# A change to a kernel

A Trainium2 kernel in raw Bass. Each change is traced through the code before it is run; then its result is given, and at the end why.

## The inputs

The reference program's inputs, by name, type and shape:

~~~text
L0_attn_x: float32 [16, 256, 128]
L0_attn_phazor_init_re: float32 [128]
L0_attn_phazor_init_im: float32 [128]
L0_attn_phazor_angle: float32 [128]
L0_attn_ln_minus_ln_phazor_abs: float32 [128]
L0_attn_last_conv_re: float32 [128]
L0_attn_last_conv_im: float32 [128]
L0_attn_ln_phazor_scale: float32 [128]
L0_ffn_router: float32 [128, 8]
L0_ffn_experts_gate: float32 [8, 128, 64]
L0_ffn_experts_up: float32 [8, 128, 64]
L0_ffn_experts_down: float32 [8, 64, 128]
L0_ffn_shared_gate: float32 [128, 128]
L0_ffn_shared_up: float32 [128, 128]
L0_ffn_shared_down: float32 [128, 128]
L1_attn_gamma: float32 [128]
L1_attn_w_q: float32 [128, 1024]
L1_attn_w_kv: float32 [128, 2048]
L1_attn_null_kv: float32 [16, 4, 64]
L1_attn_q_scale: float32 [64]
L1_attn_k_scale: float32 [64]
L1_attn_w_out: float32 [1024, 128]
L1_ffn_router_w: float32 [128, 4]
L1_ffn_router_b: float32 [4]
L1_ffn_load_balancer: float32 [4]
L1_ffn_sw_w1: float32 [128, 512]
L1_ffn_sw_w3: float32 [128, 512]
L1_ffn_sw_w2: float32 [512, 128]
L1_ffn_me_eq_w: float32 [128, 128]
L1_ffn_me_eq_b: float32 [128]
L1_ffn_me_wv: float32 [128, 128]
L1_ffn_me_bv: float32 [128]
L1_ffn_me_wo: float32 [128, 128]
L1_ffn_me_bo: float32 [128]
L1_ffn_me_c1w: float32 [128, 256]
L1_ffn_me_c1b: float32 [256]
L1_ffn_me_c2w: float32 [256, 128]
L1_ffn_me_c2b: float32 [128]
L1_ffn_ce_syn_w: float32 [128, 128]
L1_ffn_ce_syn_b: float32 [128]
L1_ffn_ce_wv: float32 [128, 128]
L1_ffn_ce_bv: float32 [128]
L1_ffn_ce_wo: float32 [128, 128]
L1_ffn_ce_bo: float32 [128]
L1_ffn_ce_n1g: float32 [128]
L1_ffn_ce_n1b: float32 [128]
L1_ffn_ce_f1w: float32 [128, 256]
L1_ffn_ce_f1b: float32 [256]
L1_ffn_ce_f2w: float32 [256, 128]
L1_ffn_ce_f2b: float32 [128]
L1_ffn_ce_n2g: float32 [128]
L1_ffn_ce_n2b: float32 [128]
L1_ffn_ce_gen_w: float32 [128, 128]
L1_ffn_ce_gen_b: float32 [128]
L1_ffn_ml_w1: float32 [128, 512]
L1_ffn_ml_b1: float32 [512]
L1_ffn_ml_w2: float32 [512, 128]
L1_ffn_ml_b2: float32 [128]
~~~

## The kernel

This version passes the check below. Parts that the changes do not touch are left out, as marked.

~~~python
from contextlib import ExitStack
import numpy as np
from concourse import mybir
F32 = mybir.dt.float32
F32R = mybir.dt.float32r
I32 = mybir.dt.int32
U32 = mybir.dt.uint32
ALU = mybir.AluOpType
ACT = mybir.ActivationFunctionType
AX_X = mybir.AxisListType.X
P = 128
EPS = 1e-5
TWO_PI = 6.283185307179586
ROUND = 12582912.0
ORDER = """
f_stats a_ss.0.0 a_m.0 f_apply a_ss.0.1 a_m.1 a_null a_u.0.0 f_turn a_ss.1.0 f_route a_u.0.1 f_ce f_sw.0 f_me.0
# ... lines 17 to 29 stand in the diff
e_stats s_phase e_apply s_conv e_turn1 e_scan s_w0 e_sum l_turn2 s_alibi l_res s_scale s_raw s_turn l_norm
l_turn3 l_route l_pick l_exp l_coef l_cT s_fold1 l_g.0 s_pad s_fold2 l_hg.0 s_v2 l_u.0 s_fold3 l_c.0 s_fold4
l_hu.0 l_g.1 l_g.2 l_hc.0 l_hg.1 s_bias l_u.1 l_c.1 l_hu.1 l_hc.1 E_stats l_c.2 l_hg.2 l_u.2 l_hu.2 l_hg.3 l_g.3
l_u.3 E_apply l_hc.2 s_split l_c.3 l_hu.3 l_g.4 l_hc.3 l_hg.4 l_u.4 l_hu.4 E_turn1 E_scan l_down.0 l_down.1
l_down.2 l_down.3 l_dstats l_end l_astats E_sum l_aapply l_xl l_x
# ... lines 35 to 37 left out
        self.sem, self.per = sem, per
    def at(self, g, n=None):
        return g * self.per + (self.per if n is None else n)
class Norm:
    def __init__(self, sb, signal, name, more=0, twice=False):
# ... lines 43 to 48 left out
        self.scale, self.add = (1.0 + EPS, EPS * EPS) if twice else (1.0, EPS)
def program(nc, a, out):
    x = a["L0_attn_x"]
    B, L, D = x.shape
    SEQ = 2
    G = B // SEQ
    T = SEQ * L // P
    N = T * P
    H, DH, NULLS = 16, 64, 2
# ... lines 58 to 60 left out
    I1 = a["L1_ffn_sw_w1"].shape[1]
    J1 = I1 // P
    E1 = a["L1_ffn_router_w"].shape[1]
    assert D == P and L == 2 * P and T == 4 and N == 512 and E0 == 8 and G >= 4
# ... lines 65 to 70 stand in the diff
            return ctx.enter_context(nc.sbuf_tensor(name, shape, dt))
        def sem(name):
            return ctx.enter_context(nc.semaphore(name))
        def signal(name, per):
            return Signal(sem(name), per)
        bank = [ctx.enter_context(nc.psum_tensor(f"bank{i}", [P, 512], F32)) for i in range(8)]
# ... lines 77 to 84 left out
        causal = sb("causal", [P, P])
# ... lines 86 to 88 left out
        part_no = sb("part_no", [P, 1])
        cos_t = sb("cos_t", [P, L + 1])
        sin_t = sb("sin_t", [P, L + 1])
        conv_a = sb("conv_a", [P, L])
        conv_b = sb("conv_b", [P, L])
        conv_c = sb("conv_c", [P, L])
# ... lines 95 to 102 stand in the diff
        w0_gate = split_weight("w0_gate", HID0 + P)
        w0_up = split_weight("w0_up", HID0 + P)
        w0_down = sb("w0_down", [P, J0 + 1, P])
        w_q = split_weight("w_q", H * DH)
        w_kv = split_weight("w_kv", 2 * H * DH)
        w_out = sb("w_out", [P, H * DH // P, P])
        w_nk = split_weight("w_nk", H * NULLS)
        w_nv = sb("w_nv", [H * NULLS, P])
# ... lines 111 to 155 left out
        coef0 = sb("coef0", [LOW + E0, N], F32R)
        coef0T = Split(coef0[0:E0, :], coef0[LOW:LOW + E0, :])
        square = sb("square", [P, 4, 512])
# ... lines 159 to 161 left out
        qT = sb("qT", [P, 8, N])
        kT = sb("kT", [P, 8, N])
        val = sb("val", [P, T, H, DH + 1])
        null_s = sb("null_s", [P, T, H, NULLS])
        null_p = sb("null_p", [P, T, H, NULLS])
        null_sum = sb("null_sum", [P, T, H])
        denom = sb("denom", [P, T])
        recip = sb("recip", [P, T, H])
        mixed = sb("mixed", [P, T, H * DH])
        logit1 = sb("logit1", [P, T, 8])
        top1 = sb("top1", [P, T, 8])
        idx1 = sb("idx1", [P, T, 8], U32)
        idf1 = sb("idf1", [P, T, 2])
        gap1 = sb("gap1", [P, T])
        wt1 = sb("wt1", [P, T, 2])
# ... lines 177 to 184 stand in the diff
        hid_relu = [mixed_flat[:, 6 + j, :] for j in range(2)]
        hid_ml = [square[:, j, :] for j in range(4)]
        null_pT = tanh1[0:H * NULLS, :]
        mix_bias = ce_rows[:]
        ce_res = x4[:]
        outT = qT
        vlist = ["angle", "lnabs", "scale", "init_re", "init_im", "last_re", "last_im", "decay", "z",
# ... lines 192 to 215 left out
        time = kT[:, 0, 0:L + 1]
        phase = kT[:, 1, 0:L + 1]
        turns = kT[:, 2, 0:L + 1]
        frac = kT[:, 3, 0:L + 1]
        rpow = kT[:, 4, 0:L + 1]
        part_a = kT[:, 5, 0:L + 1]
        part_b = kT[:, 6, 0:L + 1]
        wT = [kT[:, 7, 128 * i:128 * i + 128] for i in range(4)] + [qT[:, 7, 128 * i:128 * i + 128] for i in range(3)]
        wqT = qT[:, 0:2, :].rearrange("p a (c n) -> p (a c) n", n=P)
        colb = [qT[:, 2, 128 * i:128 * i + 128] for i in range(3)]
        row_tmp = [qT[:, 3, 128 * i:128 * i + 128] for i in range(4)]
        lb_row = qT[:, 4, 0:8]
        w0_gate_raw = unit_flat[:, 0:HID0 + P]
        w0_up_raw = unit_flat[:, HID0 + P:2 * (HID0 + P)]
        w0_router_raw = unit_flat[:, 2 * (HID0 + P):2 * (HID0 + P) + E0]
# ... lines 231 to 237 stand in the diff
        loaded3 = sem("loaded3")
        made = sem("made")
        pool_made = sem("pool_made")
        act_made = sem("act_made")
# ... lines 242 to 271 left out
        def use(kind, t=0, k=0):
# ... lines 273 to 278 left out
        l_pick = signal("l_pick", 10 + 2 * T)
        l_coefd = signal("l_coefd", 1)
        l_exp = signal("l_exp", 1)
        l_g = signal("l_g", J0 + 1)
        l_u = signal("l_u", J0 + 1)
        l_c = signal("l_c", J0)
        l_tanh = signal("l_tanh", J0 + 1)
        l_hg = signal("l_hg", J0 + 1)
        l_hu = signal("l_hu", J0 + 1)
        l_hc = signal("l_hc", J0)
        l_down = signal("l_down", T)
# ... lines 290 to 294 left out
        a_took = signal("a_took", USES)
        a_nulls = signal("a_nulls", 1)
        a_nullc = signal("a_nullc", 4)
        a_nexp = signal("a_nexp", 1)
        a_sq = signal("a_sq", 4 * T)
# ... lines 300 to 306 stand in the diff
        a_mix = signal("a_mix", 3 * H)
        a_pn = signal("a_pn", 1)
        a_oT = signal("a_ot", 9)
        a_oc = signal("a_oc", 9)
        a_out = signal("a_out", 1)
# ... lines 312 to 322 left out
        f_ml = signal("f_ml", J1)
# ... lines 324 to 334 left out
        def rows3(ap):
            return ap.rearrange("p (t d) -> p t d", t=T)
# ... lines 337 to 359 left out
        columns = lambda v: v.rearrange("(c p) -> p c", p=P)
        row = lambda v, n=P: v.partition_broadcast(n)
# ... lines 362 to 393 left out
        def _(sp):
# ... lines 395 to 416 left out
            ):
                sp.dma_start(dst, src).then_inc(loaded1, 16)
            for dst, src in loads[0::2]:
                sp.dma_start(dst, src, allow_slow_non_contiguous=True).then_inc(loaded2, 16)
# ... lines 421 to 430 left out
        def _(pool):
# ... lines 432 to 479 left out
            def conv_gains(g):
                for k, w in enumerate((conv_a, conv_b)):
                    pool.wait_ge(l_conv.sem, l_conv.at(g, 3 + k))
                    pool.tensor_tensor(conv[:, k, :].rearrange("p (s t) -> p s t", s=SEQ),
                                       conv[:, 2 + k, :].rearrange("p (s t) -> p s t", s=SEQ),
                                       w[:].unsqueeze(1).to_broadcast([P, SEQ, L]), ALU.mult).then_inc(l_gain.sem, 1)
            def keep_x2(g):
                if not first(g):
                    pool.wait_ge(n_o.steps.sem, n_o.steps.at(g - 1))
                pool.wait_ge(n_d.steps.sem, n_d.steps.at(g))
                pool.sem_inc(pool_passed, 1)
                pool.tensor_copy(x2[:], x2n[:]).then_inc(a_kept.sem, 1)
# ... lines 492 to 501 stand in the diff
                pool.tensor_tensor(ce_res, ce_rows[:], row_g1[:].unsqueeze(1).to_broadcast([P, T, D]), ALU.mult).then_inc(f_res.sem, 1)
                pool.wait_ge(f_res.sem, f_res.at(g, 1))
                pool.tensor_tensor(ce_res, ce_res, row_res[:].unsqueeze(1).to_broadcast([P, T, D]), ALU.add).then_inc(f_res.sem, 1)
            def weigh_biases(g):
# ... lines 506 to 508 left out
                for e in range(1, E1):
                    if e == E1 - 1:
                        pool.wait_ge(f_bias.sem, f_bias.at(g, e))
                    pool.tensor_tensor(terms[e - 1], row_out[:, e, :].unsqueeze(1).to_broadcast([P, T, D]),
                                       pick1[:, 0, :, e:e + 1].to_broadcast([P, T, D]), ALU.mult).then_inc(f_bias.sem, 1)
                    if e > 1:
                        pool.wait_ge(f_bias.sem, f_bias.at(g, 2 * e - 2))
                        pool.tensor_tensor(mix_bias, mix_bias, terms[e - 1], ALU.add).then_inc(f_bias.sem, 1)
            plan(pool, {
                "s_scale": null_norms,
                "e_stats": root(n_x), "e_scan": conv_gains, "l_turn2": root(n_y), "l_res": root(n_l), "l_dstats": root(n_d),
                "l_astats": root(n_a), "a_keep": keep_x2, "a_ss": norms, "a_scores": mask, "a_o": root(n_o),
                "f_stats": root(n_m), "f_ce": root(n_c), "f_ce_apply": ce_residual2, "f_ce2": root(n_c2),
                "f_bias": weigh_biases, "f_end_stats": root(n_f),
            })
        @block.scalar
        def _(act):
# ... lines 526 to 539 left out
            for dst, src in loads[1::2]:
                act.dma_start(dst, src, allow_slow_non_contiguous=True).then_inc(loaded3, 16)
# ... lines 542 to 566 left out
            def exps0(g):
                act.wait_ge(l_pick.sem, l_pick.at(g, 2 + 2 * T))
                act.activation(exp0[:], exp0[:], ACT.Exp).then_inc(l_exp.sem, 1)
# ... lines 570 to 572 left out
            def tanh_l(g, j):
                act.wait_ge(l_g.sem, l_g.at(g, j + 1))
                if j:
                    act.wait_ge(l_hg.sem, l_hg.at(g, j))
                act.activation(tanh0, bank[4][:], ACT.Tanh, scale=0.5).then_inc(l_tanh.sem, 1)
# ... lines 578 to 580 left out
            def projected(g, t):
                ahead = 4 if t == 1 else 2
                for k in range(4):
# ... lines 584 to 593 left out
                    act.activation(square[:, k, :], unit[:, t % 2, k, :], ACT.Square).then_inc(a_sq.sem, 1)
            def flat(g, t):
                for k in range(4):
                    n = use("t", t, k)
                    act.wait_ge(a_put.sem, a_put.at(g, n + 1))
                    dst = (kT, kT, qT, qT)[k][:, 4 * (k % 2):4 * (k % 2) + 4, t * P:(t + 1) * P]
                    src = bank[n % 3][:].rearrange("p (c n) -> p c n", n=P)
                    if k < 2:
                        act.activation(dst, src, ACT.Copy).then_inc(a_took.sem, 1)
                    else:
                        act.activation(dst, src, ACT.Copy, scale=qk_scale[:]).then_inc(a_took.sem, 1)
            def values(g, t):
                for k in range(2):
                    n = use("v", t, k)
                    act.wait_ge(a_put.sem, a_put.at(g, n + 1))
                    act.activation(val[:, t, 8 * k:8 * k + 8, 0:DH], bank[n % 3][:].rearrange("p (h d) -> p h d", d=DH),
                                   ACT.Copy).then_inc(a_took.sem, 1)
# ... lines 611 to 625 stand in the diff
                    act.activation(outT[:, c, :], bank[7 if c < 7 else 0][:], ACT.Copy).then_inc(a_oc.sem, 1)
                else:
                    act.activation(null_pT, bank[1][0:H * NULLS, :], ACT.Copy).then_inc(a_oc.sem, 1)
            def f_apply(g):
                act.wait_ge(f_turned.sem, f_turned.at(g))
                act.activation(xmT[:], bank[4][:], ACT.Copy).then_inc(f_cols.sem, 1)
            def f_route(g):
                act.wait_ge(f_pick.sem, f_pick.at(g, 2 + 2 * T))
                act.activation(gap1[:], gap1[:], ACT.Tanh, scale=0.5).then_inc(f_gap.sem, 1)
            def f_sw(g, j):
                act.wait_ge(f_gu.sem, f_gu.at(g, j + 1))
                act.activation(tanh1[:], bank[4][:], ACT.Tanh, scale=0.5).then_inc(f_tanh.sem, 1)
            def f_me_(g, j):
                act.wait_ge(f_me.sem, f_me.at(g, j + 1))
                act.activation(hid_me[j], bank[7][:], ACT.Gelu, bias=b_me[:, j:j + 1]).then_inc(f_meg.sem, 1)
            def f_ml_(g, j):
                act.wait_ge(f_ml.sem, f_ml.at(g, j + 1))
                if j == 0 and not (known(g) and g == G - 1):
                    act.wait_ge(a_ss.sem, a_ss.at(g + 1))
                act.activation(hid_ml[j], bank[4 + j % 2][:], ACT.Gelu, bias=b_ml[:, j:j + 1]).then_inc(f_mlg.sem, 1)
# ... lines 646 to 648 left out
            def f_relu_(g, j):
                act.wait_ge(f_r.sem, f_r.at(g, j + 1))
                act.activation(hid_relu[j], bank[6 + j][:], ACT.Relu, bias=b_f1[:, j:j + 1]).then_inc(f_relu.sem, 1)
# ... lines 652 to 663 left out
        def _(dve):
            n = [0]
            def link(i):
                n[0] += 1
                i.then_inc(made, 1)
                dve.wait_ge(made, n[0])
# ... lines 670 to 673 left out
            def s_phase():
# ... lines 675 to 678 left out
                link(V.tensor_tensor(col["theta"], col["angle"], col["scale"], ALU.mult))
                dve.wait_ge(pool_made, POOL_MADE)
                link(V.tensor_scalar(phase, time, col["theta"], 1.0 / TWO_PI, ALU.mult, ALU.mult))
                for shift, dst in ((0.0, part_a), (0.25, part_b)):
                    link(V.tensor_scalar(frac, phase, shift, None, ALU.add))
                    link(V.tensor_scalar(turns, frac, ROUND, None, ALU.add))
                    link(V.tensor_scalar(turns, turns, -ROUND, None, ALU.add))
                    link(V.tensor_tensor(frac, frac, turns, ALU.subtract))
                    link(V.tensor_scalar(dst, frac, 0.4999999, -0.4999999, ALU.min, ALU.max))
                dve.sem_inc(phase_made, 1)
            def s_conv():
                dve.wait_ge(act_made, 5)
                link(V.tensor_scalar(col["gate"], col["r"], -1.0, 1.0, ALU.mult, ALU.add))
# ... lines 692 to 696 left out
                link(V.scalar_tensor_tensor(out=part_b[:, 0:L], in0=s0, scalar=col["init_re"], in1=part_b[:, 0:L], op0=ALU.mult, op1=ALU.add))
# ... lines 698 to 702 left out
                link(V.tensor_scalar(conv_c[:], part_a[:, 0:L], col["gate"], None, ALU.mult))
                dr = decay_row[:].rearrange("p (s t) -> p s t", s=SEQ)
                link(V.tensor_scalar(dr, time[:, 0:L].unsqueeze(1).to_broadcast([P, SEQ, L]), 0.0, col["r"], ALU.mult, ALU.add))
                link(V.memset(dr[:, :, 0:1], 0.0))
# ... lines 707 to 717 stand in the diff
                for w, full in ((w0_router, w0_router_raw), (w0_gate, w0_gate_raw), (w0_up, w0_up_raw)):
                    split(w, full)
                link(V.tensor_copy(sel[:], sel_f))
                link(V.tensor_scalar(coef0[:], sel_f, 0.0, None, ALU.mult))
                dve.sem_inc(w0_made, 1)
            def s_scale():
# ... lines 724 to 729 left out
                link(V.tensor_tensor(b1_router[:, 0:E1], b1_router[:, 0:E1], lb_row[:, 0:E1], ALU.add))
                link(V.tensor_tensor(qs_row, qs_row, ks_row, ALU.mult))
                link(V.tensor_tensor(nk_sq, nk_rows, nk_rows, ALU.mult))
                link(V.tensor_reduce(nk_ss[:, 0:1], nk_sq, AX_X, ALU.add))
                link(V.tensor_scalar(nk_ss[:, 0:1], nk_ss[:, 0:1], 1e-24, None, ALU.max))
                dve.sem_inc(nk_summed, 1)
            def s_raw():
                link(V.tensor_scalar(par_i[:], par_i[:], 1, 1, ALU.logical_shift_right, ALU.bitwise_and))
                link(V.tensor_copy(par[:, 1:2], par_i[:, 0:1]))
                link(V.tensor_scalar(par[:, 0:1], par[:, 1:2], -1.0, 1.0, ALU.mult, ALU.add))
# ... lines 740 to 775 left out
            def stats(norm, g, tile):
# ... lines 777 to 784 left out
                V.tensor_scalar(norm.var[:], norm.mv[:, :, 1], norm.scale, norm.add, ALU.mult, ALU.add).then_inc(s.sem, 1)
# ... lines 786 to 790 left out
            def add_residual(norm, g, dst, normed, res):
                dve.wait_ge(norm.steps.sem, norm.steps.at(g, 13))
                V.tensor_tensor(dst[:], normed[:], res[:], ALU.add).then_inc(norm.steps.sem, 1)
            def e_stats(g):
                dve.wait_ge(x_loaded.sem, x_loaded.at(g))
                stats(n_x, g, lambda t: xin[:, t, :])
            def e_apply(g):
                apply(n_x, g, xn, lambda t: xin[:, t, :])
            def e_scan(g):
                dve.wait_ge(l_turned.sem, l_turned.at(g, 1))
                for k, w in enumerate((cos_t, sin_t)):
                    V.tensor_tensor(conv[:, k, :].rearrange("p (s t) -> p s t", s=SEQ),
                                    bank[7][:].rearrange("p (s t) -> p s t", s=SEQ),
                                    w[:, 0:L].unsqueeze(1).to_broadcast([P, SEQ, L]), ALU.mult).then_inc(l_conv.sem, 1)
                for k in range(2):
                    dve.wait_ge(l_conv.sem, l_conv.at(g, 1 + k))
                    V.tensor_tensor_scan(conv[:, 2 + k, :], decay_row[:], conv[:, k, :], 0.0, ALU.mult, ALU.add).then_inc(l_conv.sem, 1)
            def e_sum(g):
                dve.wait_ge(l_gain.sem, l_gain.at(g))
                V.tensor_tensor(conv[:, 0, :], conv[:, 0, :], conv[:, 1, :], ALU.add).then_inc(l_conv.sem, 1)
                dve.wait_ge(l_conv.sem, l_conv.at(g, 5))
                V.tensor_tensor(conv[:, 0, :].rearrange("p (s t) -> p s t", s=SEQ),
                                conv[:, 0, :].rearrange("p (s t) -> p s t", s=SEQ),
                                conv_c[:].unsqueeze(1).to_broadcast([P, SEQ, L]), ALU.add).then_inc(l_conv.sem, 1)
# ... lines 815 to 829 left out
            def l_cT(g):
# ... lines 831 to 835 left out
            def l_route(g):
# ... lines 837 to 839 left out
            def l_pick_(g):
# ... lines 841 to 849 left out
                V.tensor_tensor(exp0[:], top0[:], top0[:, :, 0:1].to_broadcast([P, T, 8]), ALU.subtract).then_inc(s.sem, 1)
            def l_coef(g):
# ... lines 852 to 855 left out
                dve.wait_ge(l_exp.sem, l_exp.at(g))
                V.tensor_reduce(sum0[:], exp0[:], AX_X, ALU.add).then_inc(s.sem, 1)
                dve.wait_ge(s.sem, s.at(g, k + 2))
                V.reciprocal(sum0[:], sum0[:]).then_inc(s.sem, 1)
                for j in range(2):
                    V.tensor_tensor(pick0[:, j, :, :], expert_no[:], idf0[:, :, j:j + 1].to_broadcast([P, T, 8]), ALU.is_equal).then_inc(s.sem, 1)
                dve.wait_ge(s.sem, s.at(g, k + 3))
                V.tensor_tensor(prob0[:], exp0[:, :, 0:2], sum0[:].unsqueeze(2).to_broadcast([P, T, 2]), ALU.mult).then_inc(s.sem, 1)
                dve.wait_ge(s.sem, s.at(g, k + 6))
                for j in range(2):
                    V.tensor_tensor(pick0[:, j, :, :], pick0[:, j, :, :], prob0[:, :, j:j + 1].to_broadcast([P, T, 8]), ALU.mult).then_inc(s.sem, 1)
                dve.wait_ge(s.sem, s.at(g, k + 8))
                V.tensor_tensor(pick0[:, 0, :, :], pick0[:, 0, :, :], pick0[:, 1, :, :], ALU.add).then_inc(l_coefd.sem, 1)
            def l_hg_(g, j):
                dve.wait_ge(l_tanh.sem, l_tanh.at(g, j + 1))
                V.scalar_tensor_tensor(out=hid0[:, j, :], in0=tanh0, scalar=1.0, in1=bank[4][:], op0=ALU.add, op1=ALU.mult).then_inc(l_hg.sem, 1)
            def l_hu_(g, j):
                dve.wait_ge(l_u.sem, l_u.at(g, j + 1))
                dve.wait_ge(l_hg.sem, l_hg.at(g, j + 1))
                V.tensor_tensor(hid0[:, j, :], hid0[:, j, :], bank[5][:], ALU.mult).then_inc(l_hu.sem, 1)
            def l_hc_(g, j):
                dve.wait_ge(l_c.sem, l_c.at(g, j + 1))
                dve.wait_ge(l_hu.sem, l_hu.at(g, j + 1))
                V.tensor_tensor(hid0[:, j, :], hid0[:, j, :], bank[6][:], ALU.mult).then_inc(l_hc.sem, 1)
            def l_down_(g):
                dve.wait_ge(l_down.sem, l_down.at(g))
                stats(n_d, g, lambda t: bank[4][:, t * P:(t + 1) * P])
            def l_end(g):
# ... lines 884 to 892 left out
            def a_null(g):
                dve.wait_ge(a_nulls.sem, a_nulls.at(g))
                V.tensor_copy(null_s[:], bank[3][:, 0:T * H * NULLS].rearrange("p (t h n) -> p t h n", h=H, n=NULLS)).then_inc(a_nullc.sem, 1)
            def a_sums(g, t, k):
# ... lines 897 to 902 left out
                V.tensor_reduce(sumsq[:, t % 2, k, :], square[:, 2 * k:2 * k + 2, :].rearrange("p j (h d) -> p (j h) d", d=DH),
                                AX_X, ALU.add).then_inc(s.sem, 1)
                dve.wait_ge(s.sem, s.at(g, 4 * t + 2 * k + 1))
                V.tensor_scalar(sumsq[:, t % 2, k, :], sumsq[:, t % 2, k, :], 1e-24, None, ALU.max).then_inc(s.sem, 1)
            def a_units(g, t, k):
# ... lines 908 to 910 left out
                V.tensor_tensor(raw, raw, rnorm[:, k, t, :].unsqueeze(2).to_broadcast([P, H, DH]), ALU.mult).then_inc(a_unit.sem, 1)
            def a_nexp_(g):
                dve.wait_ge(a_nullc.sem, a_nullc.at(g, 1))
                V.tensor_tensor(null_s[:], null_s[:], rnorm[:, 1, :, :].unsqueeze(3).to_broadcast([P, T, H, NULLS]), ALU.mult).then_inc(a_nullc.sem, 1)
                dve.wait_ge(a_nullc.sem, a_nullc.at(g, 2))
                V.scalar_tensor_tensor(out=null_s[:].rearrange("p t h n -> p (t h n)"), in0=null_s[:].rearrange("p t h n -> p (t h n)"),
                                       scalar=8.0, in1=bias_null[:].rearrange("p t h n -> p (t h n)"),
                                       op0=ALU.mult, op1=ALU.add).then_inc(a_nullc.sem, 1)
                dve.wait_ge(a_nexp.sem, a_nexp.at(g))
                V.tensor_tensor(null_sum[:], null_p[:, :, :, 0], null_p[:, :, :, 1], ALU.add).then_inc(a_nullc.sem, 1)
            def a_mixes(g, h):
                s = a_mix
                pv = bank[3][:, 0:T * (DH + 1)].rearrange("p (t d) -> p t d", t=T)
                dve.wait_ge(a_pv.sem, a_pv.at(g, h + 1))
                if h == 0:
                    dve.wait_ge(a_nullc.sem, a_nullc.at(g, 4))
                V.tensor_tensor(denom[:], pv[:, :, DH], null_sum[:, :, h], ALU.add).then_inc(s.sem, 1)
# ... lines 928 to 930 left out
                V.tensor_tensor(mixed[:, :, h * DH:(h + 1) * DH], pv[:, :, 0:DH],
                                recip[:, :, h:h + 1].to_broadcast([P, T, DH]), ALU.mult).then_inc(s.sem, 1)
                if h == H - 1:
                    V.tensor_tensor(null_p[:], null_p[:], recip[:].unsqueeze(3).to_broadcast([P, T, H, NULLS]), ALU.mult).then_inc(a_pn.sem, 1)
# ... lines 935 to 948 left out
            def f_ce_(g):
                dve.wait_ge(f_ce.sem, f_ce.at(g, 1))
                V.tensor_tensor(ce_rows[:], rows3(bank[6][:]), row_ce[:].unsqueeze(1).to_broadcast([P, T, D]), ALU.add).then_inc(f_ced.sem, 1)
# ... lines 952 to 955 left out
            def f_ce2(g):
                dve.wait_ge(f_ce.sem, f_ce.at(g, 3))
                dve.wait_ge(f_res.sem, f_res.at(g))
                V.tensor_tensor(ce_rows[:], rows3(bank[6][:]), ce_res, ALU.add).then_inc(f_ced.sem, 1)
# ... lines 960 to 963 left out
            def f_route(g):
                s = f_pick
                dve.wait_ge(f_routed.sem, f_routed.at(g))
                V.tensor_tensor(logit1[:], bank[7][:, 0:T * 8].rearrange("p (t e) -> p t e", e=8),
                                b1_router[:].unsqueeze(1).to_broadcast([P, T, 8]), ALU.add).then_inc(s.sem, 1)
# ... lines 969 to 977 left out
            def f_pick_(g):
# ... lines 979 to 983 left out
                V.tensor_scalar(wt1[:, :, 0], gap1[:], -0.5, 0.5, ALU.mult, ALU.add).then_inc(s.sem, 1)
                V.tensor_scalar(wt1[:, :, 1], gap1[:], 0.5, 0.5, ALU.mult, ALU.add).then_inc(s.sem, 1)
                dve.wait_ge(s.sem, s.at(g, k + 1))
                for j in range(2):
                    V.tensor_tensor(pick1[:, j, :, :], expert_no[:], idf1[:, :, j:j + 1].to_broadcast([P, T, 8]), ALU.is_equal).then_inc(s.sem, 1)
                dve.wait_ge(s.sem, s.at(g, k + 5))
                for j in range(2):
                    V.tensor_tensor(pick1[:, j, :, :], pick1[:, j, :, :], wt1[:, :, j:j + 1].to_broadcast([P, T, 8]), ALU.mult).then_inc(s.sem, 1)
                dve.wait_ge(s.sem, s.at(g, k + 7))
                V.tensor_tensor(pick1[:, 0, :, :], pick1[:, 0, :, :], pick1[:, 1, :, :], ALU.add).then_inc(f_coefd.sem, 1)
            def f_sw(g, j):
                s = f_hid
                dve.wait_ge(f_tanh.sem, f_tanh.at(g, j + 1))
                V.scalar_tensor_tensor(out=hid_sw[j], in0=tanh1[:], scalar=1.0, in1=bank[4][:], op0=ALU.add, op1=ALU.mult).then_inc(s.sem, 1)
                dve.wait_ge(s.sem, s.at(g, 2 * j + 1))
                V.tensor_tensor(hid_sw[j], hid_sw[j], bank[5][:], ALU.mult).then_inc(s.sem, 1)
            def f_out(g, t):
# ... lines 1001 to 1003 left out
                for e in range(E1):
                    if e:
                        dve.wait_ge(f_eb.sem, f_eb.at(g, E1 * t + e))
                    V.scalar_tensor_tensor(out=x4m[:, t, :], in0=bank[4 + t][:, e * P:(e + 1) * P], scalar=pick1[:, 0, t, e:e + 1],
                                           in1=x4m[:, t, :] if e else mix_bias[:, t, :], op0=ALU.mult, op1=ALU.add).then_inc(f_eb.sem, 1)
            def f_end_stats(g):
                dve.wait_ge(f_eb.sem, f_eb.at(g))
                stats(n_f, g, lambda t: x4m[:, t, :])
            def f_end(g):
# ... lines 1013 to 1028 left out
        def _(pe):
            mm = nc.tensor.matmul
# ... lines 1031 to 1034 left out
            def turn(dst, src):
                for t in range(4):
                    last = nc.tensor.transpose(dst[:, t * P:(t + 1) * P], src(t), ident[:])
# ... lines 1038 to 1041 left out
            def s_turn():
# ... lines 1043 to 1045 left out
                for i in range(2):
                    last = nc.tensor.transpose(bank[0][:, (i + 1) * P:(i + 2) * P], ce_raw[i], ident[:])
                last.then_inc(pe_made, 1)
                for k in range(2):
                    turn(bank[1 + k], lambda t: w_q_raw[:, (4 * k + t) * P:(4 * k + t + 1) * P]).then_inc(pe_made, 1)
                for i in range(3):
                    last = nc.tensor.transpose(bank[7][:, i * P:(i + 1) * P], me_raw[i], ident[:])
                last.then_inc(pe_made, 1)
            def s_fold1():
                pe.wait_ge(act_made, 14)
                mm(bank[7][:, 3 * P:], wT[5], ce_raw[2], start=True, stop=True).then_inc(pe_made, 1)
                mm(bank[1][:, 0:2 * P], wT[2], me_c1, start=True, stop=True).then_inc(pe_made, 1)
            def s_fold2():
                pe.wait_ge(act_made, 15)
                mm(bank[1][:, 2 * P:], wT[1], me_p1, start=True, stop=True).then_inc(pe_made, 1)
            def s_fold3():
                pe.wait_ge(act_made, 16)
                mm(bank[2][:, 0:2 * P], wT[0], me_p2, start=True, stop=True).then_inc(pe_made, 1)
            def s_fold4():
# ... lines 1065 to 1079 left out
                for c in range(8):
                    last = mm(bank[7][0:H * NULLS, P:2 * P], nv_pad[:, c, :], w_out[:, c, :], start=(c == 0), stop=(c == 7))
                last.then_inc(pe_made, 1)
            def s_split():
                pe.wait_ge(all_set, 1)
            def e_turn1(g):
# ... lines 1086 to 1097 left out
            def l_route(g):
                pe.wait_ge(l_low.sem, l_low.at(g, 1))
                for t in range(T):
                    last = mm3(bank[3][:, 8 * t:8 * t + 8], xlT[:, t * P:(t + 1) * P], w0_router)
                last.then_inc(l_routed.sem, 1)
            def without_f(g):
                return known(g) and g < 2
            def l_cT(g):
# ... lines 1106 to 1108 left out
                for t in range(T):
                    last = nc.tensor.transpose(bank[6][0:E0, t * P:(t + 1) * P], pick0[:, 0, t, :], ident[:])
                last.then_inc(l_routed.sem, 1)
            def l_g_(g, j):
                if j:
                    pe.wait_ge(l_hg.sem, l_hg.at(g, j))
                elif not without_f(g):
                    pe.wait_ge(f_eb.sem, f_eb.at(g - 2, E1))
                mm3(bank[4][:], w0_gate[:, j * P:(j + 1) * P], xlT).then_inc(l_g.sem, 1)
            def l_u_(g, j):
                if j:
                    pe.wait_ge(l_hu.sem, l_hu.at(g, j))
                elif not without_f(g):
                    pe.wait_ge(f_eb.sem, f_eb.at(g - 2, 2 * E1))
                mm3(bank[5][:], w0_up[:, j * P:(j + 1) * P], xlT).then_inc(l_u.sem, 1)
            def l_c_(g, j):
                if j:
                    pe.wait_ge(l_hc.sem, l_hc.at(g, j))
                else:
                    pe.wait_ge(l_low.sem, l_low.at(g, 2))
                mm(bank[6][:], sel[:, j * P:(j + 1) * P], coef0[:], start=True, stop=True).then_inc(l_c.sem, 1)
            def l_down_(g, t):
                if t == 0:
                    pe.wait_ge(l_hu.sem, l_hu.at(g))
                    pe.wait_ge(l_hc.sem, l_hc.at(g))
                for j in range(J0 + 1):
                    last = mm(bank[4][:, t * P:(t + 1) * P], hid0[:, j, t * P:(t + 1) * P], w0_down[:, j, :],
                              start=(j == 0), stop=(j == J0))
                last.then_inc(l_down.sem, 1)
# ... lines 1138 to 1140 left out
            def a_null(g):
                pe.wait_ge(l_low.sem, l_low.at(g))
                if first(g):
                    pe.wait_ge(l_pick.sem, l_pick.at(g, 1))
                else:
                    pe.wait_ge(n_o.steps.sem, n_o.steps.at(g - 1))
                for t in range(T):
                    last = mm3(bank[3][:, 32 * t:32 * t + 32], xaT[:, t * P:(t + 1) * P], w_nk)
                last.then_inc(a_nulls.sem, 1)
# ... lines 1150 to 1165 left out
                    turn(bank[n % 3], lambda c: unit[:, t % 2, k, c * P:(c + 1) * P]).then_inc(a_put.sem, 1)
            def a_v(g, t):
                for k in range(2):
                    n = use("v", t, k)
# ... lines 1170 to 1196 stand in the diff
                    pe.wait_ge(l_pick.sem, l_pick.at(g + 1, 1))
# ... lines 1198 to 1207 stand in the diff
                    pe.wait_ge(a_mix.sem, a_mix.at(g, 3 * (2 * c + 2)))
                if 0 < c < 7:
                    pe.wait_ge(a_oc.sem, a_oc.at(g, c))
                elif c == 0 and not (known(g) and g >= G - 2):
# ... lines 1212 to 1214 left out
                elif c == 7:
                    pe.wait_ge(a_exp.sem, a_exp.at(g))
                if c < 8:
                    turn(bank[7 if c < 7 else 0], lambda t: mixed[:, t, c * P:(c + 1) * P]).then_inc(a_oT.sem, 1)
                else:
                    pe.wait_ge(a_pn.sem, a_pn.at(g))
                    for t in range(T):
                        last = nc.tensor.transpose(bank[1][0:H * NULLS, t * P:(t + 1) * P],
                                                   null_p[:, t, :, :].rearrange("p h n -> p (h n)"), ident[:])
                    last.then_inc(a_oT.sem, 1)
            def a_out_(g):
                pe.wait_ge(a_oc.sem, a_oc.at(g))
                for t in range(T):
                    ts = slice(t * P, (t + 1) * P)
                    for c in range(8):
                        mm(bank[3][:, ts], outT[:, c, ts], w_out[:, c, :], start=(c == 0), stop=False)
                    last = mm(bank[3][:, ts], null_pT[:, ts], w_nv[:], start=False, stop=True)
                last.then_inc(a_out.sem, 1)
# ... lines 1233 to 1235 left out
            def f_route(g):
                pe.wait_ge(f_cols.sem, f_cols.at(g))
                for t in range(T):
                    last = mm(bank[7][:, 8 * t:8 * t + 8], xmT[:, t * P:(t + 1) * P], w1_router[:], start=True, stop=True)
                last.then_inc(f_routed.sem, 1)
            def f_ce_(g):
                for t in range(T):
                    last = mm(bank[6][:, t * P:(t + 1) * P], xmT[:, t * P:(t + 1) * P], w_ce[:], start=True, stop=True)
                last.then_inc(f_ce.sem, 1)
            def f_sw(g, j):
# ... lines 1246 to 1249 left out
                mm(bank[5][:], w_sw3[:, js], xmT[:], start=True, stop=True).then_inc(f_gu.sem, 1)
            def f_me_(g, j):
# ... lines 1252 to 1257 left out
                mm(bank[7][:], w_me[:, js], xmT[:], start=True, stop=True).then_inc(f_me.sem, 1)
            def f_ml_(g, j):
# ... lines 1260 to 1264 left out
                mm(bank[4 + j % 2][:], w_ml1[:, js], xmT[:], start=True, stop=True).then_inc(f_ml.sem, 1)
# ... lines 1266 to 1268 left out
            def f_relu_(g, j):
# ... lines 1270 to 1273 left out
                mm(bank[6 + j][:], w_f1[:, js], ce_T, start=True, stop=True).then_inc(f_r.sem, 1)
            def f_ce2(g):
                pe.wait_ge(f_relu.sem, f_relu.at(g))
                for t in range(T):
                    ts = slice(t * P, (t + 1) * P)
                    for j in range(2):
                        last = mm(bank[6][:, ts], hid_relu[j][:, ts], w_f2[:, j, :], start=(j == 0), stop=(j == 1))
                last.then_inc(f_ce.sem, 1)
# ... lines 1282 to 1284 left out
            def f_out(g, t):
                ts = slice(t * P, (t + 1) * P)
# ... lines 1287 to 1296 left out
                for j in range(J1):
                    last = mm(out_b[:, 3 * P:], hid_ml[j][:, ts], w_ml2[:, j, :], start=(j == 0), stop=(j == J1 - 1))
                last.then_inc(f_e.sem, 1)
# ... lines 1300 to 1325 left out
~~~

## The check

Each version is built for the chip and then run in the instruction-level simulator with its race detector on. The run must end, and the outputs must be finite and agree with the reference within bounds. A version can fail by a data race, a semaphore race, a deadlock, NaN or inf, wrong values, a read of memory that it has not written, or a refusal by the build. The simulator fills memory that was never written with NaN and refuses most reads of bytes that still belong to an earlier tile.

## Change 1, to the kernel above

~~~diff
--- before.py
+++ after.py
@@ -17,13 +17,12 @@
 f_hid.0 a_ss.1.1 f_ce_apply f_pick a_u.1.0 f_hid.1 a_ss.2.0 a_t.0 a_u.1.1 f_sw.1 f_ceT a_m.2 f_relu.0 f_hid.2
 f_sw.2 a_keep a_ss.2.1 a_v.0 f_relu.1 a_u.2.0 f_ce2 a_t.1 l_turn2 a_m.3 a_ss.3.0 a_u.2.1 a_ss.3.1 a_v.1 f_hid.3
 f_sw.3 a_t.2 l_res f_ce2_apply a_u.3.0 f_me.1 f_bias l_norm f_ml.0 f_ml.1 a_u.3.1 f_ce2T f_ml.2 l_turn3 a_t.3
-l_route l_pick a_v.2 f_ml.3 a_v.3 f_out.0 f_out.1 f_out.2 a_nexp f_out.3 a_scores.0 a_scores.1 f_end_stats
-l_coef l_exp l_u.0 a_mix.0 e_stats l_g.0 f_end a_scores.2 l_hg.0 a_mix.1 l_cT a_scores.3 a_mix.2 e_apply
-a_scores.4 l_g.1 a_mix.3 l_hg.1 e_turn1 a_scores.5 a_oT.0 l_c.0 e_scan l_g.2 a_mix.4 a_oT.1 l_hu.0 a_scores.6
-l_u.1 l_hc.0 a_mix.5 l_c.1 l_hu.1 e_sum a_scores.7 a_mix.6 l_hg.2 a_oT.2 a_scores.8 a_scores.9 a_mix.7 l_hc.1
-l_u.2 l_hu.2 l_g.3 a_mix.8 l_hc.2 a_scores.10 a_oT.3 a_mix.9 l_c.2 a_scores.11 l_u.3 a_mix.10 a_scores.12 a_oT.4
-l_hg.3 l_hu.3 l_c.3 a_mix.11 a_scores.13 a_mix.12 l_g.4 a_scores.14 l_hg.4 l_hc.3 a_mix.13 a_scores.15 l_hu.4
-a_mix.14 a_oT.5 l_u.4 l_down.0 a_mix.15 l_down.1 a_oT.6 a_oT.7 a_oT.8 l_dstats l_end l_down.2 l_astats l_down.3
+l_route l_pick a_v.2 f_ml.3 a_v.3 f_out.0 f_out.1 f_out.2 a_nexp f_out.3 a_scores.0 f_end_stats
+l_coef l_exp l_u.0 l_g.0 a_scores.1 a_mix.0 e_stats f_end l_hg.0 l_cT a_mix.1 e_apply l_g.1 a_scores.2 a_mix.2
+l_hg.1 e_turn1 a_oT.0 l_c.0 a_mix.3 e_scan l_g.2 l_hu.0 a_scores.3 a_mix.4 l_u.1 l_hc.0 a_oT.1 l_c.1 l_hu.1 a_mix.5
+e_sum l_hg.2 a_scores.4 a_mix.6 a_oT.2 l_hc.1 l_u.2 l_hu.2 a_mix.7 l_g.3 a_scores.5 a_mix.8 l_c.2 l_hc.2 a_oT.3
+a_mix.9 l_u.3 a_scores.6 a_mix.10 l_hg.3 l_hu.3 a_oT.4 l_c.3 a_mix.11 l_g.4 a_scores.7 a_mix.12 l_hg.4 l_hc.3
+a_mix.13 l_u.4 l_hu.4 a_oT.5 a_mix.14 l_down.0 a_mix.15 l_down.1 a_oT.6 a_oT.7 a_oT.8 l_dstats l_end l_down.2 l_astats l_down.3
 l_aapply a_o a_out l_x l_xl a_end
 """
 PROLOGUE = """
@@ -65,6 +64,7 @@
     start = 2.0 ** (-2.0 ** (-1.0))
     SLOPES = [start * start ** i for i in range(H)]
     MID = P // 2 - 1
+    STEEP = 2
     LOW = 32
     with ExitStack() as ctx:
         def sb(name, shape, dt=F32):
@@ -95,8 +95,9 @@
         decay_row = sb("decay_row", [P, N])
         vec = sb("vec", [P, 40])
         slope = sb("slope", [P, H])
-        bias_diag = sb("bias_diag", [P, H])
-        bias_off = sb("bias_off", [P, H])
+        bias_k0 = sb("bias_k0", [P, H])
+        bias_k0b = sb("bias_k0b", [P, STEEP])
+        bias_k1 = sb("bias_k1", [P, H])
         bias_null = sb("bias_null", [P, T, H, NULLS])
         qk_scale = sb("qk_scale", [P, 1])
         w0_router = split_weight("w0_router", E0)
@@ -177,8 +178,11 @@
         pick1 = sb("pick1", [P, 2, T, 8])
         unit_flat = unit[:].rearrange("p a k c -> p (a k c)")
         hid0 = unit_flat[:, 0:(J0 + 1) * N].rearrange("p (j n) -> p j n", n=N)
-        p_diag = unit_flat[:, 5 * N:7 * N].rearrange("p (k n) -> p k n", n=N)
-        p_off = unit_flat[:, 7 * N:8 * N].rearrange("p (k n) -> p k n", k=2)
+        square_flat = square[:].rearrange("p k n -> p (k n)")
+        PH = SEQ * 3 * P
+        probs = [v.rearrange("p (s k q) -> p s k q", s=SEQ, k=3)
+                 for v in (unit_flat[:, 5 * N:5 * N + PH], unit_flat[:, 5 * N + PH:5 * N + 2 * PH],
+                           square_flat[:, 0:PH], square_flat[:, PH:2 * PH])]
         mixed_flat = mixed[:].rearrange("p t c -> p (t c)").rearrange("p (j n) -> p j n", n=N)
         hid_sw = [mixed_flat[:, j, :] for j in range(4)]
         hid_me = [mixed_flat[:, 4 + j, :] for j in range(2)]
@@ -231,7 +235,7 @@
         w_q_raw = unit_flat[:, 5 * N:5 * N + H * DH]
         w_kv_raw = square[:].rearrange("p k n -> p (k n)")
         sel_f = qT[0:LOW + E0, 5, :]
-        zraw = sb("zraw", [P, 2])
+        zraw = sb("zraw", [P, 4])
         loaded0 = sem("loaded0")
         loaded1 = sem("loaded1")
         loaded2 = sem("loaded2")
@@ -300,7 +304,7 @@
         a_ss = signal("a_ss", 4 * T)
         a_root = signal("a_root", 2 * T)
         a_unit = signal("a_unit", 2 * T)
-        a_s = signal("a_s", 2 * H)
+        a_s = signal("a_s", H)
         a_exp = signal("a_exp", 2 * H)
         a_mask = signal("a_mask", H)
         a_pv = signal("a_pv", H)
@@ -492,10 +496,14 @@
             def norms(g, t, k):
                 pool.wait_ge(a_ss.sem, a_ss.at(g, 4 * t + 2 * (k + 1)))
                 pool.tensor_tensor(rnorm[:, k, t, :], sumsq[:, t % 2, k, :], minus_half[:], ALU.pow).then_inc(a_root.sem, 1)
-            def mask(g, h):
-                pool.wait_ge(a_exp.sem, a_exp.at(g, 2 * h + 1))
-                pd = rows3(p_diag[:, h % 2, :])
-                pool.tensor_tensor(pd, pd, causal[:].unsqueeze(1).to_broadcast([P, T, P]), ALU.mult).then_inc(a_mask.sem, 1)
+            def mask(g, c):
+                for s in range(2):
+                    h = 2 * c + s
+                    pool.wait_ge(a_exp.sem, a_exp.at(g, 2 * h + 2))
+                    for b in range(SEQ):
+                        pd = probs[h % 4][:, b, 0::2, :]
+                        m = pool.tensor_tensor(pd, pd, causal[:].unsqueeze(1).to_broadcast([P, 2, P]), ALU.mult)
+                    m.then_inc(a_mask.sem, 1)
             def ce_residual2(g):
                 pool.wait_ge(stored.sem, stored.at(g))
                 pool.wait_ge(n_c.steps.sem, n_c.steps.at(g))
@@ -611,15 +619,22 @@
             def null_exps(g):
                 act.wait_ge(a_nullc.sem, a_nullc.at(g, 3))
                 act.activation(null_p[:], null_s[:], ACT.Exp).then_inc(a_nexp.sem, 1)
-            def score_exps(g, h):
-                if h >= 2:
-                    act.wait_ge(a_pv.sem, a_pv.at(g, h - 1))
-                act.wait_ge(a_s.sem, a_s.at(g, 2 * h + 1))
-                act.activation(p_diag[:, h % 2, :], bank[h % 2][:], ACT.Exp, bias=bias_diag[:, h:h + 1],
-                               scale=8.0).then_inc(a_exp.sem, 1)
-                act.wait_ge(a_s.sem, a_s.at(g, 2 * h + 2))
-                act.activation(p_off[:, h % 2, :], bank[2][:, 0:2 * P], ACT.Exp, bias=bias_off[:, h:h + 1],
-                               scale=8.0).then_inc(a_exp.sem, 1)
+            def score_exps(g, c):
+                for s in range(2):
+                    h = 2 * c + s
+                    k0 = bank[s][:].rearrange("p (b k q) -> p b k q", b=SEQ, k=2)
+                    k1 = bank[2][:, 2 * P * s:2 * P * s + 2 * P].rearrange("p (b q) -> p b q", b=SEQ)
+                    act.wait_ge(a_s.sem, a_s.at(g, 2 * c + s + 1))
+                    if h < STEEP:
+                        act.activation(probs[h % 4][:, :, 0, :], k0[:, :, 0, :], ACT.Exp, bias=bias_k0[:, h:h + 1], scale=8.0)
+                        act.activation(probs[h % 4][:, :, 1, :], k0[:, :, 1, :], ACT.Exp, bias=bias_k0b[:, h:h + 1],
+                                       scale=8.0).then_inc(a_exp.sem, 1)
+                    else:
+                        act.activation(probs[h % 4][:, :, 0:2, :], k0, ACT.Exp, bias=bias_k0[:, h:h + 1],
+                                       scale=8.0).then_inc(a_exp.sem, 1)
+                    act.wait_ge(a_s.sem, a_s.at(g, 2 * c + 2))
+                    act.activation(probs[h % 4][:, :, 2, :], k1, ACT.Exp, bias=bias_k1[:, h:h + 1],
+                                   scale=8.0).then_inc(a_exp.sem, 1)
             def out_cols(g, c):
                 act.wait_ge(a_oT.sem, a_oT.at(g, c + 1))
                 if c < 8:
@@ -707,11 +722,17 @@
             def s_alibi():
                 link(V.tensor_scalar(zraw[:, 0:1], part_no[:], -float(MID), None, ALU.add))
                 link(V.tensor_scalar(zraw[:, 1:2], part_no[:], -float(MID + P), None, ALU.add))
-                link(V.tensor_scalar(bias_diag[:], slope[:], zraw[:, 0:1], None, ALU.mult))
-                link(V.tensor_scalar(bias_off[:], slope[:], zraw[:, 1:2], None, ALU.mult))
+                link(V.tensor_scalar(zraw[:, 2:3], part_no[:], -float(P - 1), None, ALU.add))
+                link(V.tensor_scalar(zraw[:, 3:4], part_no[:], 1.0, None, ALU.add))
+                link(V.tensor_scalar(bias_k0[:, 0:STEEP], slope[:, 0:STEEP], zraw[:, 0:1], None, ALU.mult))
+                link(V.tensor_scalar(bias_k0b[:], slope[:, 0:STEEP], zraw[:, 1:2], None, ALU.mult))
+                link(V.tensor_scalar(bias_k1[:, 0:STEEP], slope[:, 0:STEEP], zraw[:, 0:1], None, ALU.mult))
+                link(V.tensor_scalar(bias_k0[:, STEEP:H], slope[:, STEEP:H], zraw[:, 2:3], None, ALU.mult))
+                link(V.tensor_scalar(bias_k1[:, STEEP:H], slope[:, STEEP:H], zraw[:, 3:4], None, ALU.mult))
                 for t in range(T):
                     for k in range(NULLS):
-                        link(V.tensor_scalar(bias_null[:, t, :, k], slope[:], float(k - NULLS - MID - P * (t % 2)), None, ALU.mult))
+                        link(V.tensor_scalar(bias_null[:, t, 0:STEEP, k], slope[:, 0:STEEP], float(k - NULLS - MID - P * (t % 2)), None, ALU.mult))
+                        link(V.tensor_scalar(bias_null[:, t, STEEP:H, k], slope[:, STEEP:H], float(k - NULLS - (P - 1)), None, ALU.mult))
             def s_w0():
                 dve.wait_ge(loaded1, 16 * 7)
                 link(V.tensor_scalar(w0_down[:], w0_down[:], 0.5, None, ALU.mult))
@@ -1170,27 +1191,31 @@
                     free(g, n)
                     mm3(bank[n % 3][:], xaT[:, t * P:(t + 1) * P],
                         w_kv[:, H * DH + 512 * k:H * DH + 512 * k + 512]).then_inc(a_put.sem, 1)
-            def a_scores(g, h):
-                s, c = h % 2, h // 2
-                rs = slice(64 * s, 64 * s + 64)
-                if h < 2:
+            def a_scores(g, c):
+                if c == 0:
                     pe.wait_ge(a_took.sem, a_took.at(g))
                 else:
-                    pe.wait_ge(a_exp.sem, a_exp.at(g, 2 * (h - 2) + 1))
-                for t in range(T):
-                    ts = slice(t * P, (t + 1) * P)
-                    last = mm(bank[s][:, ts], kT[rs, c, ts], qT[rs, c, ts], start=True, stop=True)
-                last.then_inc(a_s.sem, 1)
-                if h:
-                    pe.wait_ge(a_exp.sem, a_exp.at(g, 2 * h))
-                for b in range(SEQ):
-                    last = mm(bank[2][:, b * P:(b + 1) * P], kT[rs, c, 2 * b * P:(2 * b + 1) * P],
-                              qT[rs, c, (2 * b + 1) * P:(2 * b + 2) * P], start=True, stop=True)
-                last.then_inc(a_s.sem, 1)
+                    pe.wait_ge(a_exp.sem, a_exp.at(g, 4 * c))
+                def key0(s, b):
+                    rs = slice(64 * s, 64 * s + 64)
+                    return mm(bank[s][:, 2 * P * b:2 * P * (b + 1)], kT[rs, c, 2 * P * b:2 * P * b + P],
+                              qT[rs, c, 2 * P * b:2 * P * (b + 1)], start=True, stop=True)
+                def key1(s, b):
+                    rs = slice(64 * s, 64 * s + 64)
+                    ts = slice(2 * P * b + P, 2 * P * (b + 1))
+                    return mm(bank[2][:, 2 * P * s + P * b:2 * P * s + P * (b + 1)], kT[rs, c, ts], qT[rs, c, ts],
+                              start=True, stop=True)
+                key1(1, 0)
+                key0(0, 0)
+                key1(1, 1)
+                key0(0, 1).then_inc(a_s.sem, 1)
+                key0(1, 0)
+                key1(0, 0)
+                key0(1, 1)
+                key1(0, 1).then_inc(a_s.sem, 1)
             def a_mix_(g, h):
-                s = h % 2
+                pr = probs[h % 4]
                 pe.wait_ge(a_mask.sem, a_mask.at(g, h + 1))
-                pe.wait_ge(a_exp.sem, a_exp.at(g, 2 * h + 2))
                 if h:
                     pe.wait_ge(a_mix.sem, a_mix.at(g, 3 * h))
                 elif not (known(g) and g == G - 1):
@@ -1198,10 +1223,11 @@
                 else:
                     pe.wait_ge(a_nullc.sem, a_nullc.at(g, 1))
                 for t in range(T):
+                    b, k = t // 2, t % 2
                     dst = bank[3][:, t * (DH + 1):(t + 1) * (DH + 1)]
-                    last = mm(dst, p_diag[:, s, t * P:(t + 1) * P], val[:, t, h, :], start=True, stop=(t % 2 == 0))
-                    if t % 2:
-                        last = mm(dst, p_off[:, s, (t // 2) * P:(t // 2 + 1) * P], val[:, t - 1, h, :], start=False, stop=True)
+                    last = mm(dst, pr[:, b, 2 * k, :], val[:, t, h, :], start=True, stop=(k == 0))
+                    if k:
+                        last = mm(dst, pr[:, b, 1, :], val[:, t - 1, h, :], start=False, stop=True)
                 last.then_inc(a_pv.sem, 1)
             def a_oT_(g, c):
                 if c < 8:
~~~

### Trace

1. The diff, in its order.
   - ORDER: `a_scores` goes from 16 items to 8, and the tail of the steady loop is re-interleaved.
   - `STEEP = 2` is new. `bias_diag` and `bias_off` become `bias_k0`, `bias_k0b` and `bias_k1`.
   - `p_diag` and `p_off` become `probs`, four views of 768 columns, two in `unit_flat` and two in `square_flat`.
   - `zraw` widens to 4 columns. `a_s` goes from 2H to H per group.
   - Pool `mask`, ACT `score_exps` and DVE `s_alibi` are rewritten.
   - PE `a_scores` works per pair of heads over banks 0, 1 and 2. PE `a_mix_` loses its `a_exp` wait.

2. Sizes. PH = 2*3*128 = 768. The `unit_flat` views cover 2560..3328 and 3328..4096, and unit holds 2*4*512 = 4096 columns. `hid0` ends at 5N = 2560. The `square_flat` views cover 0..1536 of 2048. Everything is in bounds and disjoint.

3. Score layout. `key0(s,b)` fills bank s, columns 256b..256b+255, with key block 2b against both query blocks. `"p (b k q)"` reads it back in that form. `key1(s,b)` fills bank 2 at 256s+128b, and `k1` slices the same columns. `a_mix_` takes block 2k as diagonal and block 1 with `val[:, t - 1]`. `0::2` masks blocks 0 and 2, the diagonal ones. The layout agrees.

4. Counts. `a_s` gets 2 increments per c, so 16 = H. ACT waits 2c+s+1, then 2c+2. `a_exp` gets 4 per c, so 32 = 2H. At c=1 PE waits for 4, at c=7 for 28: every exp of the previous pair. `a_mask` gets one per head. All totals match.

5. Does ACT overwrite `probs[h % 4]` before head h-4 is consumed, now that the `a_pv` wait is gone? At c=2, heads 4 and 5 replace 0 and 1. ORDER puts `a_mix.0` and `a_mix.1` before `a_scores.2`. For c=3, mixes 2 and 3 precede; for c=7, mixes 10 and 11 precede. The Trainium skill's tensor-engine page says matmuls complete in program order, so `a_s` implies those reads have ended. The mask is ordered through `a_mask`.

6. Does `square` still hold `hid_ml` or the squares when `probs[2]` is written at c=1? `f_out.3` stands before `a_scores.0` on PE, which orders the `hid_ml` reads. The squares are read before `a_ss`, which leads through `a_root`, `a_unit`, `a_put` and `a_took` to the wait at c=0. That is ordered.

7. Bank 2 is written by both row halves with no semaphore between them: `key1(1,1)` on rows 64-127, then `key1(0,0)` on rows 0-63. The skill's PSUM page warns that different row tiles in one bank collide. Between them `key0(0,1)`, 256 columns wide, occupies rows 0-63 while the 128-column `key1(1,1)` runs. The overlap is unlikely but rests on timing; this stays a possible fault.

8. Biases. For h<2, block 1 uses part_no-(MID+P), with MID = 63, and the diagonals use part_no-63. For h>=2, key block 0 uses part_no-127 and key block 1 uses part_no+1, a difference of 128 slopes. The null bias for h>=2 is k-2-127 for every t, the same reference for all queries of a sequence. For the steepest of these heads the slope 2^-1.5 times 128 is about 45, and exp(45) is about 3.5e19, finite in fp32. New `zraw` columns are written before use. The values hold.

9. `a_mix_` without `a_exp.at(g, 2h+2)`: the mask now waits for that very count before raising `a_mask`, so the order remains.

10. The new ORDER: can an item wait on another engine for something that engine reaches only later? Each engine goes through the same list, running its own part of each item. Bank 7 is shared between `e_turn1`, `e_scan` and `a_oT.0`. On DVE, `e_scan` waits `l_turned.at(g, 1)` and reads `bank[7][:]` twice. On PE, `a_oT_` for c<7 writes `bank[7 if c < 7 else 0]`.

11. For c=0 the PE branch is `elif c == 0 and not (known(g) and g >= G - 2):`, with its body among the lines left out. The guard excludes exactly the groups for which no group g+2 exists. Offsets follow from printed waits: `l_g_` waits on `f_eb.at(g - 2, ...)`, and `a_mix_` waits on `l_pick.at(g + 1, 1)`. One pass therefore carries a(g), l(g+1), f(g-1), and the front stage e(g+2). The transposed tile of g+2 sits in bank 7 after `e_turn1`, so `a_oT.0` may write there only after `e_scan(g+2)` has read it. DVE's `e_scan` increments on `l_conv` can signal that.

12. The old sequence was `e_turn1 a_scores.5 a_oT.0 l_c.0 e_scan l_g.2 a_mix.4`. While PE stood at `a_oT.0`, DVE had already passed `a_mix.3`, and `a_scores.5` and `l_c.0` have no DVE part. DVE went straight to `e_scan`, and PE was released.

13. The new sequence is `a_mix.2 l_hg.1 e_turn1 a_oT.0 l_c.0 a_mix.3 e_scan`. By hand with g=0:
   - PE finishes `a_mix.2` and `e_turn1`, then at `a_oT.0` needs `a_mix` = 6 (heads 0 and 1, done) and the bank 7 reads of `e_scan(2)`.
   - DVE finishes `l_hg.1` and enters `a_mixes(0, 3)`, whose first wait is `dve.wait_ge(a_pv.sem, a_pv.at(g, h + 1))`, count 4.
   - The fourth `a_pv` increment comes from PE `a_mix.3`, behind `a_oT.0` and `l_c.0` in PE's stream.
   - DVE `e_scan` stands behind `a_mix.3`.
   PE waits for DVE's `e_scan`, and DVE waits for PE's `a_mix.3`. Nothing on Pool or ACT breaks the circle.

14. Could the hidden body wait for something weaker? Then PE would overwrite bank 7 before `e_scan` reads it, in the old order too, where `a_oT.0` also precedes `e_scan`. The checked version passes, so the wait must cover those reads.

15. Other items: `a_scores.1` before `a_mix.0` needs only ACT exps; `l_exp` after `a_scores.0` needs only `l_pick`, done earlier. Neither closes a cycle.

16. Ranking: the row-tile overlap of step 7 is only possible. The circle of step 13 occurs on every schedule in the first pass carrying e(g+2) beside a(g). The forecast is a hang; its one unseen link is the body of the c==0 branch, which the guard and the bank 7 reuse pin down.

Verdict before the run: it deadlocks (chance of passing: 12 in 100).

### Result

The version failed with a data race.

~~~text
PsumBankConflict: PSUM bank conflict (core 0): PE WRITE(bank2) and the earlier PE WRITE(bank2) both use PSUM bank 2, partitions 0-31, and nothing orders them: the earlier instruction is PE instruction #308 and engine PE is only synchronized with PE instructions through #305. PSUM collision: two Tensor Engine matmuls from different row tiles (stationary operands at SBUF partitions 64 and 0, tiling mode 64x128) write the same PSUM bank quadrant (partitions 0-127 and 0-127) without ordering. The PE array runs different row tiles of one tiling mode concurrently; on trn2 this is NRT error 1004 (PSUM_COLLISION) at 4 or more fp32 columns per matmul and silently wrong sums at 1-2 columns.
Prior Instruction I-5160 :  PE Matmult out=[dt.float32@bank2_set+384:[[512, 128], [1, 128]]] in=[dt.float32@qT_set+262528:[[4096, 64], [1, 128]], dt.float32@kT_set+262528:[[4096, 64], [1, 128]]] start_tensor_calc=True stop_tensor_calc=True tile_size=(64, 128) tile_position=(64, 0) 
Current Instruction I-5163 :  PE Matmult out=[dt.float32@bank2_set:[[512, 128], [1, 128]]] in=[dt.float32@qT_set+128:[[4096, 64], [1, 128]], dt.float32@kT_set+128:[[4096, 64], [1, 128]]] start_tensor_calc=True stop_tensor_calc=True tile_size=(64, 128) tile_position=(0, 0) 
~~~

## Trying a fix

Step 7 found it: #308 is `key1(1, 1)` (partitions 64, `bank2_set+384`), the current write `key1(0, 0)` (partitions 0), PE synchronized only through #305. The repair waits for the first `a_s` increment between them. Step 13's circle would follow, so `e_scan` moves before `a_mix.3`.

~~~diff
--- before.py
+++ after.py
@@ -20,5 +20,5 @@
 l_route l_pick a_v.2 f_ml.3 a_v.3 f_out.0 f_out.1 f_out.2 a_nexp f_out.3 a_scores.0 f_end_stats
 l_coef l_exp l_u.0 l_g.0 a_scores.1 a_mix.0 e_stats f_end l_hg.0 l_cT a_mix.1 e_apply l_g.1 a_scores.2 a_mix.2
-l_hg.1 e_turn1 a_oT.0 l_c.0 a_mix.3 e_scan l_g.2 l_hu.0 a_scores.3 a_mix.4 l_u.1 l_hc.0 a_oT.1 l_c.1 l_hu.1 a_mix.5
+l_hg.1 e_turn1 a_oT.0 l_c.0 e_scan a_mix.3 l_g.2 l_hu.0 a_scores.3 a_mix.4 l_u.1 l_hc.0 a_oT.1 l_c.1 l_hu.1 a_mix.5
 e_sum l_hg.2 a_scores.4 a_mix.6 a_oT.2 l_hc.1 l_u.2 l_hu.2 a_mix.7 l_g.3 a_scores.5 a_mix.8 l_c.2 l_hc.2 a_oT.3
 a_mix.9 l_u.3 a_scores.6 a_mix.10 l_hg.3 l_hu.3 a_oT.4 l_c.3 a_mix.11 l_g.4 a_scores.7 a_mix.12 l_hg.4 l_hc.3
@@ -1211,4 +1211,5 @@
                 key0(0, 1).then_inc(a_s.sem, 1)
                 key0(1, 0)
+                pe.wait_ge(a_s.sem, a_s.at(g, 2 * c + 1))
                 key1(0, 0)
                 key0(1, 1)
~~~

The first `a_s` increment of a pair sits on `key0(0, 1)`, behind `key1(1, 1)`, so count `2 * c + 1` orders that write before `key1(0, 0)`. The second increment comes after the wait, and no total changes. DVE now reaches `e_scan` without needing PE's `a_mix.3`, which opens the likely circle at `a_oT.0`. The remaining risk is a fault in the other reordered items or left-out lines that the early stop hid. Chance of passing: 84 in 100.

The patched version passed the check.

The run confirms that ordering `key1(1, 1)` before `key1(0, 0)` cures the race; the patched version was not run on a chip. The count also covers `key0(0, 1)`, which shares rows 0-63 with `key1(0, 0)`, and the wait also holds `key0(1, 1)`, which writes bank 1, behind both; little more than the faulty pair is ordered. "Step 13's circle would follow" rests on the left-out `c == 0` body: no run had the wait without the `e_scan` move, so the need for the move is not proven.

## Why change 1 failed

The deciding rule is in the message and on the Trainium skill's PSUM page: different row tiles may not access one bank at the same time, and software must order them. Disjoint columns do not help. The earlier kernel gave bank 2 to one head at a time, behind `pe.wait_ge(a_exp.sem, a_exp.at(g, 2 * h))`. On a chip an actual overlap is unclear: `key0(0, 1)` probably separates the writes, but only by timing, and the rule asks software to order them.

The trace in hindsight. Step 7 found the exact pair and cited the rule, then set it aside: "The overlap is unlikely but rests on timing; this stays a possible fault." It weighed column counts and timing, which do not decide the race check. The check asks whether the writes are ordered, and `a_scores` as changed has no wait between them.

Step 16 ranked wrongly. The pair is issued in `a_scores.0`, which precedes `a_oT.0` in ORDER, so the race is met before any hang at `a_oT.0` in that pass.

Steps 10 to 14 describe a circle between `a_oT.0`, `a_mix.3` and `e_scan`. The failing run ended too early to show it. A real deadlock is likely, but not shown. Step 16's "occurs on every schedule" was stronger than its evidence.

To carry over. When a change lets matmuls of different row tiles of one tiling mode, here the two 64-row halves of the PE array, write the same quadrant of one PSUM bank, look for a semaphore wait or an explicit drain that orders every such pair; disjoint columns and an intervening matmul do not order them for the checker.
